# Attention block followed by a routed mixture-of-experts layer

A Trainium2 kernel in raw Bass, and a series of changes to it. Each change is traced through the code, then its result is given.

Each engine has its own program. A first loop over steps FIRST to LAST runs attention and routing for eight batches, and gpsimd scatters the resulting rows into `hs`, grouped by expert. A second loop over EFIRST to ELAST runs 24 expert tiles in groups of three, S with one 128-row block and B and C with two: gpsimd gathers rows into `xs` and weights into `raw`, tensor transposes and multiplies, scalar and vector make high and low halves, and gpsimd adds the scaled result into `out`. The numbers in `EX` place an instruction only within its own engine's program; a group adds 92 to them. Across engines the order comes from semaphore counts, and `Program.wait_ge` drops a wait whose count that engine has already passed.

## The inputs

The reference program's inputs, by name, type and shape:

~~~text
x: float32 [8, 256, 512]
ctx_2048: float32 [8, 256, 512]
_lenS2: int32 [8]
L0_xattn_w_q: float32 [512, 512]
L0_xattn_b_q: float32 [512]
L0_xattn_w_k: float32 [512, 512]
L0_xattn_b_k: float32 [512]
L0_xattn_w_v: float32 [512, 512]
L0_xattn_b_v: float32 [512]
L0_xattn_w_k_img: float32 [512, 512]
L0_xattn_b_k_img: float32 [512]
L0_xattn_w_v_img: float32 [512, 512]
L0_xattn_b_v_img: float32 [512]
L0_xattn_w_o: float32 [512, 512]
L0_xattn_b_o: float32 [512]
L0_xattn_g_q: float32 [512]
L0_xattn_g_k: float32 [512]
L0_xattn_g_k_img: float32 [512]
L0_ffn_router_weight: float32 [8, 512]
L0_ffn_router_bias: float32 [8]
L0_ffn_gate_up_proj: float32 [8, 512, 1024]
L0_ffn_gate_up_proj_bias: float32 [8, 1024]
L0_ffn_down_proj: float32 [8, 512, 512]
L0_ffn_down_proj_bias: float32 [8, 512]
~~~

## The kernel

This version passes the check below. Parts that the changes do not touch are left out, as marked.

~~~python
from collections import defaultdict
from contextlib import ExitStack
import numpy as np
import concourse.bass as bass
from concourse import mybir
F32 = mybir.dt.float32
F32R = mybir.dt.float32r
BF16 = mybir.dt.bfloat16
U32 = mybir.dt.uint32
I32 = mybir.dt.int32
ALU = mybir.AluOpType
ACT = mybir.ActivationFunctionType
AX = mybir.AxisListType.X
B = 8
S = 256
D = 512
NH = 16
HD = 32
C = 4
NE = 8
T = 2048
LN_EPS = 1e-5
RMS_EPS = 1e-6
SCALE = 1.0 / float(np.sqrt(np.float32(HD)))
ALPHA = 1.702
LIMIT = 7.0
NT = 24
BIG = 15
NS = 18
ER = 2048
RW = 521
SKIP = 4096
DUMP = NE * ER
FAR = 65536
GW = 2048
DW = 2056
KIND = "SBB" * 7 + "SBS"
def before(size):
    return [0] + [int(n) for n in np.cumsum([size[k] for k in KIND])]
BI = before({"B": 1, "S": 0})
SI = before({"B": 0, "S": 1})
RI = before({"B": 2, "S": 1})
UI = before({"B": 4, "S": 2})
def rows(i):
    return range(RI[i + 1] - RI[i])
def drained(u):
    i = next(i for i in range(NT) if u <= UI[i + 1])
    return u, 4 * BI[i] + (u - UI[i] if KIND[i] == "B" else 0)
SLOT = ["SBC"[i % 3] if KIND[i] == "B" else "S" for i in range(NT)]
GROUP = 92
EX = {
    "S": {
        "turn": -29, "u0": 6, "u1": 8, "act": 35, "down0": 58, "V.xl": -31, "V.gate0": -2, "V.gate1": 18, "V.sl": 32,
        "V.w0": -25, "V.w1": -10, "V.w2": 27, "A.xh": -35, "A.sig": 12, "A.sh": 34, "A.w0": -28, "A.w1": -17,
        "A.w2": 12, "A.sc0": 68, "G.x": -97, "G.w0": -49, "G.w1": -48, "G.w2": -13, "G.add": 52,
    },
    "B": {
        "turn": -15, "u0": 34, "u1": 39, "u2": 45, "u3": 53, "down0": 92, "down1": 99, "V.xl": 11, "V.gate0": 32,
        "V.gate1": 35, "V.gate2": 40, "V.gate3": 51, "V.act0": 36, "V.act1": 41, "V.act2": 56, "V.act3": 58,
        "V.al0": 44, "V.al1": 57, "V.al2": 70, "V.al3": 72, "V.w0": 8, "V.w1": 11, "V.w2": 52, "A.xh": -4,
        "A.us0": 43, "A.us1": 44, "A.us2": 56, "A.us3": 58, "A.ah0": 47, "A.ah1": 54, "A.ah2": 68, "A.ah3": 70,
        "A.w0": -6, "A.w1": 12, "A.w2": 49, "A.sc0": 92, "A.sc1": 96, "G.x": -66, "G.w0": -30, "G.w1": -16,
        "G.w2": 23, "G.add": 88,
    },
    "C": {
        "turn": 29, "u0": 63, "u1": 67, "u2": 71, "u3": 88, "down0": 104, "down1": 119, "V.xl": 31, "V.gate0": 59,
        "V.gate1": 70, "V.gate2": 73, "V.gate3": 86, "V.act0": 72, "V.act1": 79, "V.act2": 85, "V.act3": 89,
        "V.al0": 80, "V.al1": 85, "V.al2": 92, "V.al3": 94, "V.w0": 31, "V.w1": 34, "V.w2": 86, "A.xh": 21,
        "A.us0": 74, "A.us1": 77, "A.us2": 84, "A.us3": 90, "A.ah0": 80, "A.ah1": 85, "A.ah2": 92, "A.ah3": 95,
        "A.w0": 24, "A.w1": 37, "A.w2": 85, "A.sc0": 113, "A.sc1": 115, "G.x": -14, "G.w0": 7, "G.w1": 16, "G.w2": 45,
        "G.add": 116,
    },
}
def step(i, name):
    return EX[SLOT[i]][name] + GROUP * (i // 3) + (2 * GROUP // 3 if SLOT[i] == "S" and i % 3 else 0)
TILES = defaultdict(list)
for _i in range(NT):
    for _n in EX[SLOT[_i]]:
        TILES[step(_i, _n), _n].append(_i)
def tile_at(s, name):
    return TILES.get((s, name), ())
STEPS = [step(i, name) for i in range(NT) for name in EX[SLOT[i]]]
EFIRST = min(STEPS)
ELAST = max(STEPS) + 1
TURNS = [use for *_, use in sorted([(step(i, "turn"), 0, r, ("x", i, r)) for i in range(NT) for r in rows(i)]
                                   + [(step(i, "act"), 1, 0, ("s", i, 0)) for i in range(NT) if KIND[i] == "S"])]
PERIOD = 100
AT = {
    "x0": -25, "x1": -19, "k0": -14, "q0": -11, "k1": 4, "q1": 5, "v0": 30, "v1": 35, "hk0": -2, "hq0": 9, "hk1": 24,
    "hq1": 28, "peak0": 32, "peak1": 54, "peak2": 75, "peak3": 87, "m0": 37, "m1": 71, "m2": 82, "m3": 89, "prob0": 50,
    "prob1": 73, "prob2": 84, "prob3": 101, "val0": 55, "val1": 82, "val2": 89, "val3": 104, "o0": 122, "o1": 124,
# ... lines 92 to 103 left out
ONCE = {
    "A.w0": -74, "A.w1": -6, "A.w2": 4, "A.w3": 27, "V.w0": -41, "V.rows": -3, "V.first": 2, "V.w1": -1, "V.w2": 18,
    "V.gates": 102, "V.more": 58, "V.w3": 48, "fold": 13, "A.e0": 796, "V.e0": 795, "A.e1": 806, "V.e1": 810,
    "A.e2": 813, "V.e2": 825, "S.e": 766,
}
FIRST = min(list(AT.values()) + list(ONCE.values()))
LAST = max(AT.values()) + PERIOD * (B - 1) + 1
BANK = {"x0": 6, "x1": 6, "k0": 4, "q0": 5, "k1": 4, "q1": 5, "v0": 4, "v1": 5, "hk0": 6, "hq0": 6, "hk1": 6, "hq1": 6,
        "m0": 6, "val0": 7, "m1": 6, "val1": 7, "m2": 6, "val2": 7, "m3": 6, "val3": 7, "fold": 7,
        "o0": 4, "r0": 6, "o1": 5, "r1": 6, "router": 4, "rank": 5, "scores": 4, "bias0": 5, "bias1": 4}
BY_ACT = {"k0", "k1", "v0", "v1", "scores", "m0", "m1", "m2", "m3", "r0", "r1"}
def at(s, name):
    b, rest = divmod(s - AT[name], PERIOD)
    return (b,) if rest == 0 and 0 <= b < B else ()
USES = {k: sorted((AT[n] + PERIOD * b, i, n, b) for i, n in enumerate(BANK) if BANK[n] == k and n != "fold" for b in range(B)) for k in (4, 5, 6, 7)}
USES[7] = sorted(USES[7] + [(ONCE["fold"], list(BANK).index("fold"), "fold", 0)])
LOGITS = [(n, b) for _, _, n, b in sorted((AT[n] + PERIOD * b, n[4], n, b) for n in AT if n[:4] in ("peak", "prob") for b in range(B))]
PLACE = {(n, b): i for k in USES for i, (_, _, n, b) in enumerate(USES[k])}
def count(k, engine, n):
    return sum((name in BY_ACT) == (engine == "act") for _, _, name, _ in USES[k][:n])
class Program:
    def __init__(self, engine):
        self.engine = engine
        self.past = {}
    def wait_ge(self, semaphore, n):
        if n > self.past.get(id(semaphore), 0):
            self.engine.wait_ge(semaphore, n)
            self.past[id(semaphore)] = n
class Own:
    def __init__(self, program, semaphore):
        self.program = program
        self.semaphore = semaphore
        self.n = 0
    def done(self, instruction):
        instruction.then_inc(self.semaphore, 1)
        self.n += 1
    def wait(self):
        self.program.wait_ge(self.semaphore, self.n)
def program(nc, x, ctxT, wqkvo, bias, bvT, bd3, rwT, wga, wgb, wd, cst, sel4, cm, gb2, out):
    hs = nc.dram_tensor("hs", (DUMP + 1, RW), F32, kind="Internal").ap()
    with ExitStack() as top:
        named = {}
        def S_(name):
            if name not in named:
                named[name] = top.enter_context(nc.semaphore(name))
            return named[name]
        def sb(ctx, name, shape, dt=F32, side=None):
            return ctx.enter_context(nc.sbuf_tensor(name, shape, dt, side=side))
        quad = top.enter_context(nc.psum_tensor("quad", [128, 4, 512], F32))
        bank = [quad[:, j, :] for j in range(4)] + [top.enter_context(nc.psum_tensor(f"bank{i}", [128, 512], F32))[:] for i in range(4, 8)]
        def emptied(name, b):
            k, i = BANK[name], PLACE[name, b]
            engine = "act" if name in BY_ACT else "dve"
            return S_(f"bank{k}_{engine}"), count(k, engine, i + 1)
        def bank_free(P, name, b):
            i = PLACE[name, b]
            if i:
                P.wait_ge(*emptied(*USES[BANK[name]][i - 1][2:]))
        def quad_free(P, name, b):
            i = LOGITS.index((name, b))
            if i:
                last, b0 = LOGITS[i - 1]
                P.wait_ge(S_("peak_out") if last[:4] == "peak" else S_("prob"), 4 * b0 + int(last[4]) + 1)
        def bank_done(P, k):
            for engine in ("dve", "act"):
                P.wait_ge(S_(f"bank{k}_{engine}"), count(k, engine, len(USES[k])))
        ident = sb(top, "ident", [128, 128])
        tri = sb(top, "tri", [128, 128], BF16)
# ... lines 172 to 177 left out
        IOTA = cmt[:, 0:32].rearrange("p (t j e) -> p t j e", t=2, j=2)
        EBASE = cmt[:, 32:40]
        RB = cmt[:, 40:56]
        PIDX = cmt[:, 56:57]
        NL = cmt[0:24, 57:58]
        NL2 = cmt[0:2, 58:59]
        NLG = cmt[32:48, 57:58]
        PM8 = cmt[32:48, 59:60]
        PI = cmt[:, 60:60 + NT]
        M0 = cmt[:, 84:92]
        CEIL = cmt[:, 92:100]
        PAIRS = cmt[:, 100:108]
        LASTS = cmt[:, 108:116]
        TOK = cmt[:, 116:132]
        IR = cmt[:, 132:132 + 2 * NT].rearrange("p (i r) -> p i r", r=2)
# ... lines 193 to 208 left out
        Ei = sb(top, "Ei", [128, NT])
        ohE = sb(top, "ohE", [128, NT, NE])
        br = sb(top, "br", [128, 3 * D], F32R)
        gx = sb(top, "gx", [128, 2 * NT], U32)
        wx = sb(top, "wx", [128, NT], U32)
        ba = sb(top, "ba", [128, NT])
        ctx = ExitStack()
        WH = [sb(ctx, f"wh{i}", [128, C * D], F32R) for i in range(3)]
        WL = [sb(ctx, f"wl{i}", [128, C * D], F32R) for i in range(3)]
# ... lines 218 to 223 left out
        hn = sb(ctx, "hn", [128, D])
        WH.append(sb(ctx, "wh3", [128, C * D], F32R))
        WL.append(sb(ctx, "wl3", [128, C * D], F32R))
        gg = sb(ctx, "gg", [128, D])
        one2 = sb(ctx, "one2", [2, 128], F32R)
# ... lines 229 to 250 left out
        xb = [sb(ctx, f"xb{i}", [128, 2, D]) for i in range(2)]
        hr = [sb(ctx, f"hr{i}", [128, RW]) for i in range(2)]
        h2t = [sb(ctx, f"h2t{i}", [128, 512]) for i in range(2)]
        bds = sb(ctx, "bds", [24, D], F32R)
# ... lines 255 to 269 left out
        M = sb(ctx, "M", [128, 2, NE], BF16)
# ... lines 271 to 286 left out
        selr = pf[2][:]
        trir = xb[0][:, 1, 0:128]
        dump = hr[1][0:1, :]
        UNITS = ("k0", "q0", "k1", "q1", "v0", "v1")
        gbt = br[32:48, 0:2 * D]
        W = {"k": 0, "q": 1, "v": 2, "o": 3}
        wh = [sb(top, "eh0", [128, 3, GW], F32R)]
        wl = [sb(top, "el0", [128, 3, GW], F32R)]
        raw = [sb(top, f"raw{i}", [128, DW]) for i in range(3)]
        gb = [sb(top, f"gb{i}", [128, 8]) for i in range(2)]
        xs = [sb(top, f"xs{i}", [128, 2, RW]) for i in range(2)]
        xh = [sb(top, f"xh{i}", [128, C, S], F32R) for i in range(2)]
        xl = [sb(top, f"xl{i}", [128, C, S], F32R) for i in range(2)]
        ga = [sb(top, f"ga{i}", [128, S]) for i in range(3)]
        up = [sb(top, f"up{i}", [128, S]) for i in range(3)]
        sg = [sb(top, f"sg{i}", [128, S]) for i in range(3)]
        ah = [sb(top, f"ah{i}", [128, C, S], F32R) for i in range(2)]
        al = [sb(top, f"al{i}", [128, C, S], F32R) for i in range(2)]
        ys = [sb(top, f"ys{i}", [128, D]) for i in range(2)]
        ww = [sb(top, f"ww{i}", [128, 2]) for i in range(3)]
        pw = sb(top, "pw", [128, 2, NE])
        xs.append(sb(top, "xs2", [128, 2, RW]))
        oh16 = [sb(top, f"oh16{i}", [128, 128], F32R) for i in range(2)]
        b18 = sb(top, "b18", [128, NT, NS + 1])
        ohG = sb(top, "ohG", [128, NT, NS])
        pv = sb(top, "pv", [128, NT, NS])
        wh.append(sb(top, "eh1", [128, 3, GW], F32R))
        wl.append(sb(top, "el1", [128, 3, GW], F32R))
        gus = sb(top, "gus", [128, 2, D])
        sgs = sb(top, "sgs", [128, D])
        def xs_loads(i):
            return 16 * sum(len(rows(j)) for j in range(i % 3, i + 1, 3))
        def over_weights(P):
            P.wait_ge(S_("proj"), 6 * B)
            P.wait_ge(S_("ln_out"), 2 * B)
            P.wait_ge(S_("d_blank"), 32 * B)
        def over_attention(P):
            over_weights(P)
            P.wait_ge(S_("o_proj"), 2 * B)
        def over(P):
            over_attention(P)
            for k in range(4, 8):
                bank_done(P, k)
            P.wait_ge(S_("slots"), B)
            for t in range(2):
                P.wait_ge(S_(f"d_ob{t}"), 32 * B // 2)
                P.wait_ge(S_(f"d_sc{t}"), 32 * B)
        def tensor(e):
            P = Program(e)
            def three(o, lh, ll, rh, rl, more=False):
                n = len(lh)
                for c in range(n):
                    e.matmul(o, lh[c], rh[c], start=c == 0, stop=False)
                    e.matmul(o, lh[c], rl[c], start=False, stop=False)
                    done = e.matmul(o, ll[c], rh[c], start=False, stop=c == n - 1 and not more)
                return done
            def turn(o, src, n):
                for k in range(n):
                    done = e.transpose(o[:, k * 128:(k + 1) * 128], src[:, k * 128:(k + 1) * 128], ident[:])
                return done
            def turn_norm(b, t):
                P.wait_ge(S_("ln_out"), 2 * b + t + 1)
                P.wait_ge(S_("d_ident"), 16)
                bank_free(P, f"x{t}", b)
                turn(bank[6], hn, 4).then_inc(S_("n_turned"), 1)
            def project(b, i):
                name = UNITS[i]
# ... lines 354 to 375 left out
            def turn_head(b, i):
                u = 4 * b + i
                P.wait_ge(*emptied(UNITS[i], b))
                bank_free(P, "h" + UNITS[i], b)
                turn(bank[6], pf[u % 3], 4).then_inc(S_("h_turned"), 1)
            def peak(b, g):
                kh, qh = (kqh[i][b % 2] for i in range(2))
# ... lines 383 to 392 left out
            def turn_max(b, g):
                P.wait_ge(S_("peak_out"), 4 * b + g + 1)
                bank_free(P, f"m{g}", b)
                turn(bank[6], mx[:].rearrange("p t n -> p (t n)"), 2).then_inc(S_("m_turned"), 1)
            def probs(b, g):
                kh, qh = (kqh[i][b % 2] for i in range(2))
# ... lines 399 to 427 left out
            def fold_bias():
                P.wait_ge(S_("d_w3"), 16)
                P.wait_ge(S_("d_bv"), 16)
                bank_free(P, "fold", 0)
                for c in range(C):
                    done = e.matmul(bank[7], bvr[:, c * 128:(c + 1) * 128], wraw[1][:, c * D:(c + 1) * D], start=c == 0, stop=c == C - 1)
                done.then_inc(S_("bv_wo"), 1)
# ... lines 435 to 446 left out
            def turn_rows(b, t):
                P.wait_ge(S_("hr"), 2 * b + t + 1)
                bank_free(P, f"r{t}", b)
                turn(bank[6], hr[t], 4).then_inc(S_("r_turned"), 1)
            def router(b):
                for t in range(2):
# ... lines 453 to 471 left out
            def turn_scores(b):
                P.wait_ge(S_("score3"), b + 1)
                bank_free(P, "scores", b)
                for t in range(2):
                    done = e.transpose(bank[BANK["scores"]][0:24, t * 128:(t + 1) * 128], sc3[:, t, :, :].rearrange("p a e -> p (a e)"), ident[:])
                done.then_inc(S_("sc_turned"), 1)
            def add_bias(b, t):
                P.wait_ge(*emptied("scores", b))
                P.wait_ge(S_("bds"), 1)
                bank_free(P, f"bias{t}", b)
                e.matmul(bank[BANK[f"bias{t}"]], s3t[:, t * 128:(t + 1) * 128], bds[:], start=True, stop=True).then_inc(S_("biased"), 1)
            for s in range(FIRST, LAST):
# ... lines 484 to 505 left out
                        out_project(b, t)
                    for b in at(s, f"r{t}"):
                        turn_rows(b, t)
                for b in at(s, "router"):
                    router(b)
                for b in at(s, "rank"):
                    rank(b)
                for b in at(s, "scores"):
                    turn_scores(b)
                for t in range(2):
                    for b in at(s, f"bias{t}"):
                        add_bias(b, t)
            def turn_bank(use):
                u = TURNS.index(use)
                if u < 2:
                    bank_done(P, 4 + u)
                else:
                    kind, i, r = TURNS[u - 2]
                    P.wait_ge(*((S_("x_lo"), RI[i] + r + 1) if kind == "x" else (S_("s_lo"), SI[i] + 1)))
                return bank[4 + u % 2]
            def turn_x(i):
                for r in rows(i):
                    P.wait_ge(S_(f"d_xs{i % 3}"), xs_loads(i))
                    turn(turn_bank(("x", i, r)), xs[i % 3][:, r, :], 4).then_inc(S_("x_turned"), 1)
            def bank_of_tile(i, u):
                n = UI[i] + u
                P.wait_ge(S_("x_lo"), RI[i + 1])
                P.wait_ge(S_("e_lo0"), i + 1)
                P.wait_ge(S_("e_lo1"), i + 1)
                P.wait_ge(S_("prob"), 4 * B)
                if n >= 4:
                    by_vector, by_scalar = drained(n - 3)
                    P.wait_ge(S_("gate_in"), by_vector)
                    P.wait_ge(S_("up_in"), by_scalar)
                return bank[n % 4]
            def gate_up(i, m):
                p = i % 2
                k = bank_of_tile(i, m)
                for h in range(2):
                    o = k[:, h * 256:(h + 1) * 256]
                    for c in range(C):
                        off = (c % 2) * 1024 + h * 512 + m * 128
                        lh = wh[p][:, c // 2, off:off + 128]
                        ll = wl[p][:, c // 2, off:off + 128]
                        e.matmul(o, lh, xh[p][:, c, :], start=c == 0, stop=False)
# ... lines 551 to 566 left out
            def turn_act(i):
                P.wait_ge(S_("s_act"), SI[i] + 1)
                turn(turn_bank(("s", i, 0)), sgs, 4).then_inc(S_("s_turned"), 1)
            def down(i, r):
                p = i % 2
                n = RI[i] + r
                lh = [ah[p][:, c, r * 128:(r + 1) * 128] for c in range(C)]
                ll = [al[p][:, c, r * 128:(r + 1) * 128] for c in range(C)]
# ... lines 575 to 584 left out
            for s in range(EFIRST, ELAST):
                for i in tile_at(s, "turn"):
                    turn_x(i)
                for i in tile_at(s, "act"):
# ... lines 589 to 598 left out
        def vector(e):
            P = Program(e)
# ... lines 601 to 613 left out
            def norm(b, t):
                P.wait_ge(S_("ln_root"), b + 1)
                P.wait_ge(S_("n_turned"), 2 * b + t)
                own.wait()
                e.tensor_scalar(hn[:], xt[:, t, :], mv[:, t, 0:1], rs[:, t:t + 1], ALU.subtract, ALU.mult).then_inc(S_("ln_out"), 1)
            def norm_low(b, t):
                P.wait_ge(S_("n_hi"), 2 * b + t + 1)
                e.tensor_tensor(htl[:, :, t * 128:(t + 1) * 128], bank[6].rearrange("p (c n) -> p c n", c=4),
                                hth[:, :, t * 128:(t + 1) * 128].bitcast(F32), ALU.subtract).then_inc(emptied(f"x{t}", b)[0], 1)
            def weight_low(w):
                for c in range(C):
                    P.wait_ge(S_("w_hi"), C * w + c + 1)
                    p = slice(c * D, (c + 1) * D)
                    e.tensor_tensor(WL[w][:, p], wraw[w % 2][:, p], WH[w][:, p].bitcast(F32), ALU.subtract).then_inc(S_("w_lo"), 1)
# ... lines 628 to 692 left out
            def reduce_peak(b, g):
                n = 4 * b + g
                P.wait_ge(S_("peak"), n + 1)
                P.wait_ge(S_("m_turned"), n)
                P.wait_ge(S_("dve_own"), 1)
                e.tensor_reduce(mx[:].rearrange("p t (j k) -> p j t k", k=32)[:, :, :, g], quad[:].rearrange("p j (t n) -> p j t n", t=2),
                                AX, ALU.max, negate=True).then_inc(S_("peak_out"), 1)
            def divide(b, g):
                v = 4 * b + g
# ... lines 702 to 792 left out
            def add_base(b, t):
                P.wait_ge(S_("biased"), 2 * b + t + 1)
                e.tensor_tensor(xb[b % 2][:, t, :], bank[BANK[f"bias{t}"]], xb[b % 2][:, t, :], ALU.add).then_inc(emptied(f"bias{t}", b)[0], 1)
            def chain(instruction):
                own.done(instruction)
                own.wait()
            def tiles():
# ... lines 800 to 815 left out
                own.done(e.tensor_scalar(ends[:, 1:9], an[:], 2.0, None, ALU.mult))
                own.done(e.tensor_scalar(ends[:, 9:10], an[:, 7:8], 2.0, 2.0 * BIG, ALU.mult, ALU.max))
                own.done(e.tensor_tensor(cn[:], an[:], af[:], ALU.subtract))
                chain(e.tensor_tensor_scan(un[:], onef[:, 0:NE], sf[:], 0.0, ALU.mult, ALU.add))
                own.done(e.scalar_tensor_tensor(out=vb[:, 1:9], in0=cn[:], scalar=-256.0, in1=PAIRS, op0=ALU.mult, op1=ALU.add))
                chain(e.tensor_scalar(ends[:, 10:18], un[:], ends[:, 9:10], None, ALU.add))
                own.done(e.tensor_tensor(b18[:, :, 1:NS + 1], PI.unsqueeze(2).to_broadcast([128, NT, NS]),
                                         ends[:].unsqueeze(1).to_broadcast([128, NT, NS]), ALU.is_ge))
                chain(e.tensor_tensor(sf[:], ends[:, 10:18], sf[:], ALU.subtract))
                chain(e.tensor_tensor(sf[:], sf[:], uf[:], ALU.subtract))
                own.done(e.scalar_tensor_tensor(out=vb[:, 10:18], in0=sf[:], scalar=-128.0, in1=LASTS, op0=ALU.mult, op1=ALU.add))
                chain(e.tensor_tensor(ohG[:], b18[:, :, 0:NS], b18[:, :, 1:NS + 1], ALU.subtract))
                for n, v in ((0, vb), (1, vend)):
                    chain(e.tensor_tensor(pv[:], ohG[:], v[:].unsqueeze(1).to_broadcast([128, NT, NS]), ALU.mult))
                    chain(e.tensor_reduce(bv[:, n, :], pv[:], AX, ALU.add))
                chain(e.tensor_tensor(gr[:], IR, bv[:, 0, :].unsqueeze(2).to_broadcast([128, NT, 2]), ALU.add))
                chain(e.tensor_tensor(gf[:], gr[:], bv[:, 1, :].unsqueeze(2).to_broadcast([128, NT, 2]), ALU.is_ge))
                chain(e.scalar_tensor_tensor(out=gr[:], in0=gf[:], scalar=float(FAR), in1=gr[:], op0=ALU.mult, op1=ALU.add))
                chain(e.tensor_scalar(gr[:], gr[:], float(DUMP), None, ALU.min))
                e.tensor_copy(gx[:], gr[:].rearrange("p i r -> p (i r)")).then_inc(S_("gx_set"), 1)
                chain(e.tensor_tensor(ohE[:], ohG[:, :, 1:9], ohG[:, :, 10:18], ALU.add))
                chain(e.tensor_tensor(ohE[:, :, 0], ohE[:, :, 0], ohG[:, :, 0], ALU.add))
                chain(e.tensor_tensor(pv[:, :, 0:NE], ohE[:], cmt[:, 0:NE].unsqueeze(1).to_broadcast([128, NT, NE]), ALU.mult))
                chain(e.tensor_reduce(Ei[:], pv[:, :, 0:NE], AX, ALU.add))
                chain(e.tensor_scalar(gf[:, :, 0], Ei[:], 128.0, PIDX, ALU.mult, ALU.add))
                e.tensor_copy(wx[:], gf[:, :, 0]).then_inc(S_("wx_set"), 1)
            def split_low(i, part):
                p = i % 2
                if part == 1:
                    P.wait_ge(S_("d_raw1") if i else S_("d_first1"), 16 * max(i, 1))
                    if i > 1:
                        by_vector, by_scalar = drained(UI[i - 1])
# ... lines 848 to 857 left out
            for s in range(FIRST, LAST):
                for w in range(4):
                    if s == ONCE[f"V.w{w}"]:
                        weight_low(w)
                if s == ONCE["V.rows"]:
                    bias_rows()
                if s == ONCE["V.first"]:
# ... lines 865 to 882 left out
                for g in range(4):
                    for b in at(s, f"V.max{g}"):
                        reduce_peak(b, g)
                    for b in at(s, f"V.div{g}"):
# ... lines 887 to 893 left out
                    choose(b)
                for b in at(s, "V.weigh"):
                    weigh(b)
                for b in at(s, "V.place"):
                    place(b)
                    if b == B - 1:
                        tiles()
                for part in range(3):
                    if s == ONCE[f"V.e{part}"]:
                        split_low(0, part)
                for t in range(2):
                    for b in at(s, f"V.base{t}"):
                        add_base(b, t)
            def x_low(i):
                p = i % 2
                for r in rows(i):
                    P.wait_ge(S_("x_hi"), RI[i] + r + 1)
                    k = 4 + TURNS.index(("x", i, r)) % 2
                    e.tensor_tensor(xl[p][:, :, r * 128:(r + 1) * 128], bank[k].rearrange("p (c n) -> p c n", c=4),
                                    xh[p][:, :, r * 128:(r + 1) * 128].bitcast(F32), ALU.subtract).then_inc(S_("x_lo"), 1)
                n = len(rows(i))
                P.wait_ge(S_(f"d_xs{i % 3}"), xs_loads(i))
                e.tensor_copy(ti[:, 2 * i:2 * i + n], xs[i % 3][:, 0:n, 520]).then_inc(S_("ti"), 1)
                e.tensor_tensor(pw[:, 0:n, :], xs[i % 3][:, 0:n, 512:520], ohE[:, i, :].unsqueeze(1).to_broadcast([128, n, NE]),
                                ALU.mult).then_inc(S_("pw"), 1)
                if KIND[i] == "S":
                    if i == 0:
                        over(P)
                    P.wait_ge(S_("gate_up"), UI[i - 6] + 2 if i >= 6 else 0)
                    e.tensor_scalar(oh16[SI[i] % 2][32:48, :], Ei[32:48, i:i + 1].to_broadcast([16, 128]), PM8, None,
                                    ALU.is_equal).then_inc(S_("oh16"), 1)
                P.wait_ge(S_("pw"), i + 1)
                P.wait_ge(S_("scaled"), RI[max(i - 2, 0)])
                e.tensor_reduce(ww[i % 3][:, 0:n], pw[:, 0:n, :], AX, ALU.add).then_inc(S_("ww"), 1)
                P.wait_ge(S_("ww"), i + 1)
            def gate(i, m):
                n = C * BI[i] + m
                u = UI[i] + m
                q = n % 3
                P.wait_ge(S_("gate_up"), u + 1)
                P.wait_ge(S_("gb_set"), i + 1)
                P.wait_ge(S_("glu"), n - 2)
                e.tensor_scalar(ga[q][:], bank[u % 4][:, 0:256], gb[i % 2][:, m:m + 1], LIMIT, ALU.add, ALU.min).then_inc(S_("gate_in"), 1)
            def activate(n):
                q = n % 3
                i = BI.index(n // C + 1) - 1
                P.wait_ge(S_("up_in"), n + 1)
                P.wait_ge(S_("gate_in"), UI[i] + n % C + 1)
                chain(e.tensor_scalar(up[q][:], up[q][:], LIMIT, -LIMIT, ALU.min, ALU.max))
                chain(e.scalar_tensor_tensor(out=up[q][:], in0=up[q][:], scalar=1.0, in1=ga[q][:], op0=ALU.add, op1=ALU.mult))
                P.wait_ge(S_("sigm"), n + 1)
                e.tensor_tensor(sg[q][:], up[q][:], sg[q][:], ALU.mult).then_inc(S_("glu"), 1)
            def activate_low(n):
                m = n % C
                p = (BI.index(n // C + 1) - 1) % 2
                P.wait_ge(S_("act_hi"), n + 1)
                e.tensor_tensor(al[p][:, m, :], sg[n % 3][:], ah[p][:, m, :].bitcast(F32), ALU.subtract).then_inc(S_("act_lo"), 1)
            def gates(i):
                u = UI[i]
                P.wait_ge(S_("gate_up"), u + 1)
                P.wait_ge(S_("s_act"), SI[i])
                e.tensor_scalar(gus[:, 0, :], bank[u % 4], LIMIT, None, ALU.min).then_inc(S_("gate_in"), 1)
            def ups(i):
                u = UI[i] + 1
                P.wait_ge(S_("gate_up"), u + 1)
                e.tensor_scalar(gus[:, 1, :], bank[u % 4], LIMIT, -LIMIT, ALU.min, ALU.max).then_inc(S_("gate_in"), 1)
                P.wait_ge(S_("gate_in"), u + 1)
                chain(e.scalar_tensor_tensor(out=gus[:, 1, :], in0=gus[:, 1, :], scalar=1.0, in1=gus[:, 0, :], op0=ALU.add, op1=ALU.mult))
                P.wait_ge(S_("s_sigm"), SI[i] + 1)
                e.tensor_tensor(sgs[:], gus[:, 1, :], sgs[:], ALU.mult).then_inc(S_("s_act"), 1)
            def turned_low(i):
                p = i % 2
                k = 4 + TURNS.index(("s", i, 0)) % 2
                P.wait_ge(S_("s_hi"), SI[i] + 1)
                e.tensor_tensor(al[p][:, :, 0:128], bank[k].rearrange("p (c n) -> p c n", c=4),
                                ah[p][:, :, 0:128].bitcast(F32), ALU.subtract).then_inc(S_("s_lo"), 1)
# ... lines 970 to 990 left out
        def scalar(e):
            P = Program(e)
            def norm_high(b, t):
                P.wait_ge(S_("n_turned"), 2 * b + t + 1)
                P.wait_ge(S_("proj"), 6 * (b - 1) + 4)
                e.activation(hth[:, :, t * 128:(t + 1) * 128], bank[6].rearrange("p (c n) -> p c n", c=4), ACT.Copy).then_inc(S_("n_hi"), 1)
            def weight_high(w):
                for c in range(C):
                    P.wait_ge(S_(f"d_w{w}" if w else f"d_w0{c}"), 16)
                    p = slice(c * D, (c + 1) * D)
                    e.activation(WH[w][:, p], wraw[w % 2][:, p], ACT.Copy).then_inc(S_("w_hi"), 1)
            def context_high(b):
                P.wait_ge(S_("d_c"), 16 * (b + 1))
                P.wait_ge(S_("proj"), 6 * b)
                e.activation(cth[:], cr[:], ACT.Copy).then_inc(S_("ctx_hi"), 1)
            def square(b, i):
                P.wait_ge(S_("proj"), 6 * b + i + 1)
                P.wait_ge(S_("root"), 4 * (b - 1) + i + 1)
                P.wait_ge(S_("squared"), 4 * b + i - 1)
                e.activation(sqj[i % 2][:], bank[BANK[UNITS[i]]], ACT.Square, scale=float(1.0 / np.sqrt(D)), accum_out=ss[i][:]).then_inc(S_("squared"), 1)
            def normalise(b, i):
                u = 4 * b + i
                P.wait_ge(S_("root"), u + 1)
                P.wait_ge(S_("sel_set"), 1)
                P.wait_ge(S_("h_turned"), u - 2)
                e.activation(pf[u % 3][:], bank[BANK[UNITS[i]]], ACT.Copy, scale=sr[i][:, 0:1]).then_inc(emptied(UNITS[i], b)[0], 1)
            def head_high(b, i):
                t = i // 2
                P.wait_ge(S_("h_turned"), 4 * b + i + 1)
                P.wait_ge(S_("logit"), 4 * (b - 1))
                e.activation(kqh[i % 2][b % 2][:, :, t * 128:(t + 1) * 128], bank[6].rearrange("p (c n) -> p c n", c=4),
                             ACT.Copy).then_inc(S_("h_hi"), 1)
            def value_copy(b, t):
                P.wait_ge(S_("proj"), 6 * b + 5 + t)
                P.wait_ge(S_("value"), 4 * (b - 1))
                e.activation(vt[b % 2][:, t * D:(t + 1) * D], bank[BANK[f"v{t}"]], ACT.Copy).then_inc(emptied(f"v{t}", b)[0], 1)
            def max_copy(b, g):
                P.wait_ge(S_("m_turned"), 4 * b + g + 1)
                P.wait_ge(S_("logit"), 4 * b + g - 1)
                e.activation(nm[g % 2][:], bank[6][:, 0:256], ACT.Copy).then_inc(emptied(f"m{g}", b)[0], 1)
# ... lines 1031 to 1038 left out
            def out_high(b, g):
                v = 4 * b + g
                P.wait_ge(*emptied(f"val{g}", b))
                P.wait_ge(S_("o_proj"), 2 * b)
                P.wait_ge(S_("bo_set"), 1)
                e.activation(oh_[:, g, :], of[v % 2][:], ACT.Copy).then_inc(S_("o_hi"), 1)
            def row_copy(b, t):
                P.wait_ge(S_("r_turned"), 2 * b + t + 1)
                P.wait_ge(S_("logits"), b)
                e.activation(h2t[t][:], bank[6], ACT.Copy).then_inc(emptied(f"r{t}", b)[0], 1)
            def split_high(i, part):
                p = i % 2
                P.wait_ge(S_(f"d_raw{part}") if i else S_(f"d_first{part}"), 16 * max(i, 1))
                P.wait_ge(*((S_("gate_up"), UI[max(i - 1, 0)]) if part < 2 else (S_("down"), RI[max(i - 1, 0)])))
                if i == 0:
                    over_weights(P)
# ... lines 1055 to 1098 left out
            def x_high(i):
                p = i % 2
                for r in rows(i):
                    P.wait_ge(S_("x_turned"), RI[i] + r + 1)
                    P.wait_ge(S_("gate_up"), UI[max(i - 1, 0)])
                    k = 4 + TURNS.index(("x", i, r)) % 2
                    e.activation(xh[p][:, :, r * 128:(r + 1) * 128], bank[k].rearrange("p (c n) -> p c n", c=4),
                                 ACT.Copy).then_inc(S_("x_hi"), 1)
# ... lines 1107 to 1115 left out
            def act_high(n):
                m = n % C
                i = BI.index(n // C + 1) - 1
                P.wait_ge(S_("glu"), n + 1)
                P.wait_ge(S_("down"), RI[max(i - 1, 0)])
                e.activation(ah[i % 2][:, m, :], sg[n % 3][:], ACT.Copy).then_inc(S_("act_hi"), 1)
            def sigmoid(i):
                P.wait_ge(S_("gate_in"), UI[i] + 1)
                P.wait_ge(S_("s_turned"), SI[i])
                e.activation(sgs[:], gus[:, 0, :], ACT.Sigmoid, scale=ALPHA).then_inc(S_("s_sigm"), 1)
            def turned_high(i):
                p = i % 2
                k = 4 + TURNS.index(("s", i, 0)) % 2
                P.wait_ge(S_("s_turned"), SI[i] + 1)
                P.wait_ge(S_("down"), RI[max(i - 1, 0)])
                e.activation(ah[p][:, :, 0:128], bank[k].rearrange("p (c n) -> p c n", c=4), ACT.Copy).then_inc(S_("s_hi"), 1)
            def scale_rows(i, r):
                n = RI[i] + r
                P.wait_ge(S_("down"), n + 1)
                P.wait_ge(S_("ww"), i + 1)
                P.wait_ge(S_(f"d_add{n % 2}"), 16 * (n // 2))
                e.activation(ys[n % 2][:], bank[6 + n % 2], ACT.Copy, scale=ww[i % 3][:, r:r + 1]).then_inc(S_("scaled"), 1)
# ... lines 1138 to 1156 left out
        def gpsimd(e):
            P = Program(e)
# ... lines 1159 to 1163 left out
            def root(dst, var, tmp, eps, exponent, sem):
                own.done(e.tensor_scalar(tmp, var, eps, None, ALU.add))
                own.wait()
                e.tensor_tensor(dst, tmp, exponent, ALU.pow).then_inc(sem, 1)
            def context_low(b):
                P.wait_ge(S_("ctx_hi"), b + 1)
                P.wait_ge(S_("proj"), 6 * b)
                e.tensor_tensor(ctl[:], cr[:], cth[:].bitcast(F32), ALU.subtract).then_inc(S_("ctx_lo"), 1)
            for s in range(FIRST, LAST):
# ... lines 1173 to 1185 left out
                    for b in at(s, f"G.ol{g}"):
                        v = 4 * b + g
                        P.wait_ge(S_("o_hi"), v + 1)
                        P.wait_ge(S_("o_proj"), 2 * b)
                        e.tensor_tensor(ol_[:, g, :], of[v % 2][:], oh_[:, g, :].bitcast(F32), ALU.subtract).then_inc(S_("o_lo"), 1)
                for t in range(2):
                    for b in at(s, f"G.root2_{t}"):
                        P.wait_ge(S_("var2"), 2 * b + t + 1)
                        root(rsB[t][:], mvB[t][:, 1:2], veB[t][:], LN_EPS, half[:, 0:1], S_("root2"))
                for b in at(s, "G.slots"):
                    P.wait_ge(S_("slots"), b + 1)
                    P.wait_ge(S_("weighed"), 2 * b + 2)
                    P.wait_ge(S_("d_blank"), 32 * (b + 1))
                    for t in range(2):
                        P.wait_ge(S_("hr"), 2 * b + t + 1)
                        for j in range(2):
                            n = 2 * t + j
                            e.indirect_dma_start(
                                hs, bass.IndirectOffsetOnAxis(ap=si[b % 2][:, n:n + 1], axis=0), hr[t][:], None).then_inc(S_(f"d_sc{t}"), 16)
            def fetch_x(i):
                P.wait_ge(S_("gx_set"), 1)
                P.wait_ge(S_("x_turned"), RI[max(i - 2, 0)])
                P.wait_ge(S_("pw"), i - 2)
                over_attention(P)
                P.wait_ge(S_("d_dump"), 16)
                for t in range(2):
                    P.wait_ge(S_(f"d_sc{t}"), 32 * B)
                for r in rows(i):
                    e.indirect_dma_start(xs[i % 3][:, r, :], None, hs, bass.IndirectOffsetOnAxis(ap=gx[:, 2 * i + r:2 * i + r + 1], axis=0)
                                         ).then_inc(S_(f"d_xs{i % 3}"), 16)
            def fetch_w(i, part):
                src = (wga, wgb, wd)[part]
                n = DW if part == 1 else GW
                P.wait_ge(S_("wx_set"), 1)
                P.wait_ge(S_(f"e_lo{part}"), i)
                e.indirect_dma_start(raw[part][:, 0:n], None, src, bass.IndirectOffsetOnAxis(ap=wx[:, i:i + 1], axis=0)
                                     ).then_inc(S_(f"d_raw{part}"), 16)
            def add_rows(i):
                P.wait_ge(S_("ti"), i + 1)
                for t in range(2):
                    P.wait_ge(S_(f"d_ob{t}"), 32 * B // 2)
                P.wait_ge(S_("d_add0"), 16 * ((RI[i] + 1) // 2))
                P.wait_ge(S_("d_add1"), 16 * (RI[i] // 2))
                for r in rows(i):
                    n = RI[i] + r
                    P.wait_ge(S_("scaled"), n + 1)
                    e.indirect_dma_start(
                        out, bass.IndirectOffsetOnAxis(ap=ti[:, 2 * i + r:2 * i + r + 1], axis=0), ys[n % 2][:], None,
                        bounds_check=T - 1, oob_is_err=False, compute_op=ALU.add).then_inc(S_(f"d_add{n % 2}"), 16)
            for s in range(EFIRST, ELAST):
                for i in tile_at(s, "G.x"):
# ... lines 1237 to 1243 left out
        def sync(e):
            P = Program(e)
            def load_x(b):
                P.wait_ge(S_("ln_out"), 2 * b)
                e.dma_start(xt[:], x[b * S:(b + 1) * S, :].rearrange("(t p) d -> p t d", p=128)).then_inc(S_("d_x"), 16)
            def load_context(b):
                P.wait_ge(S_("ctx_lo"), b)
                e.dma_start(cr[:], ctxT[b]).then_inc(S_("d_c"), 16)
            def load_weight(w):
                if w >= 2:
                    P.wait_ge(S_("w_lo"), C * (w - 1))
                e.dma_start(wraw[w % 2], wqkvo[w]).then_inc(S_(f"d_w{w}"), 16)
# ... lines 1256 to 1285 left out
            P.wait_ge(S_("dump_set"), 1)
            e.dma_start(hs[DUMP:DUMP + 1, :], dump).then_inc(S_("d_dump"), 16)
            for s in range(FIRST, LAST):
                for b in at(s, "S.load"):
# ... lines 1290 to 1292 left out
                for b in at(s, "S.blank"):
                    P.wait_ge(S_("w_hi"), 4)
                    for t in range(2):
                        r0 = b * S + t * 128
                        e.dma_start(hs[0:DUMP, :].rearrange("(e n) w -> e n w", e=NE)[:, r0:r0 + 128, :].rearrange("e p w -> p e w"),
                                    WH[0][:, 0:RW].bitcast(F32).unsqueeze(1).to_broadcast([128, NE, RW])).then_inc(S_("d_blank"), 16)
                for b in at(s, "S.resid"):
                    load_residual(b)
# ... lines 1301 to 1305 left out
                for t in range(2):
                    for b in at(s, f"S.out{t}"):
                        P.wait_ge(*emptied(f"bias{t}", b))
                        e.dma_start(out[b * S + t * 128:b * S + (t + 1) * 128, :], xb[b % 2][:, t, :]).then_inc(S_(f"d_ob{b % 2}"), 16)
            P.wait_ge(S_("d_add0"), 16 * ((RI[NT] + 1) // 2))
            P.wait_ge(S_("d_add1"), 16 * (RI[NT] // 2))
            for t in range(2):
                P.wait_ge(S_(f"d_ob{t}"), 32 * B // 2)
# ... lines 1314 to 1319 left out
def constants():
# ... lines 1321 to 1325 left out
    cm[:, 0:32] = np.tile(np.arange(8), 4)
# ... lines 1327 to 1341 left out
    cm[:, 132:] = p[:, None] + np.repeat(128 * first, 2)[None, :] + np.tile([0, 128], NT)[None, :]
# ... lines 1343 to 1346 left out
def kernel(**inputs):
# ... lines 1348 to 1354 left out
    cm[:, 40:56] = np.tile(g[f + "router_bias"], 2)[None, :]
# ... lines 1356 to 1378 left out
    args = [nc.dram_tensor(k, v.shape, _mybir.dt.from_np(v.dtype), kind="ExternalInput").ap() for k, v in arrays.items()]
    args.append(nc.dram_tensor("out_0", (T, D), _mybir.dt.float32, kind="ExternalOutput").ap())
# ... lines 1381 to 1384 left out
~~~

## The check

Each version is built for the chip and then run in the instruction-level simulator with its race detector on. The run must end, and the outputs must be finite and agree with the reference within bounds. A version can fail by a data race (a PSUM bank conflict among them), a semaphore race, a deadlock, NaN or inf, wrong values, a read of memory that it has not written, or a refusal by the build. The simulator fills memory that was never written with NaN and refuses most reads of bytes that still belong to an earlier tile.

## Change 1, to the kernel above

~~~diff
--- before.py
+++ after.py
@@ -1204,8 +1204,8 @@
                                 hs, bass.IndirectOffsetOnAxis(ap=si[b % 2][:, n:n + 1], axis=0), hr[t][:], None).then_inc(S_(f"d_sc{t}"), 16)
             def fetch_x(i):
                 P.wait_ge(S_("gx_set"), 1)
-                P.wait_ge(S_("x_turned"), RI[max(i - 2, 0)])
-                P.wait_ge(S_("pw"), i - 2)
+                P.wait_ge(S_("x_turned"), RI[max(i - 1, 0)])
+                P.wait_ge(S_("pw"), i - 1)
                 over_attention(P)
                 P.wait_ge(S_("d_dump"), 16)
                 for t in range(2):
~~~

In `fetch_x`, the two waits that precede the gather into `xs[i % 3]` now ask for `x_turned` and `pw` one tile further on, through tile i - 2 instead of i - 3. Two things are to be checked: whether the gpsimd program can reach both counts without needing anything it issues after that `fetch_x`, and whether the waits still cover every read of `xs[i % 3]` by tile i - 3.

Tile 3's `fetch_x` stands at gpsimd step -5 and asks for `x_turned` >= RI[2] = 3 and `pw` >= 2. Tile 1 supplies both, at tensor step -15 and vector step 11; vector's `split_low` parts at 8 and 11 use weights gathered at -30 and -16. In later groups the next gpsimd work is the previous B tile's `add_rows` at -4, first needed by scalar's `scale_rows` of a C tile at 21. A B tile's fetch, at 26, needs the C tile's turn at 29 and `x_low` at 31, whose rows left at -14; the weights issued next, at 43, are split from scalar step 64. A C tile's fetch at -14 needs the S tile's steps -29 and -31. No circle forms.

Tile i - 3 reads `xs[i % 3]` in its transposes, in the copy to `ti` and in the product `pw`. The two counts cover tiles 0 to i - 2. The Trainium skill's page "PSUM — Partial Sum Buffer" says matmuls complete in program order and vector's queue is strict FIFO, so the copy, ahead of the product, is covered too.

Verdict: it passes the check.

Result: the version passed the check.

## Change 2, on top of change 1

~~~diff
--- before.py
+++ after.py
@@ -52,14 +52,14 @@
     "S": {
         "turn": -29, "u0": 6, "u1": 8, "act": 35, "down0": 58, "V.xl": -31, "V.gate0": -2, "V.gate1": 18, "V.sl": 32,
         "V.w0": -25, "V.w1": -10, "V.w2": 27, "A.xh": -35, "A.sig": 12, "A.sh": 34, "A.w0": -28, "A.w1": -17,
-        "A.w2": 12, "A.sc0": 68, "G.x": -97, "G.w0": -49, "G.w1": -48, "G.w2": -13, "G.add": 52,
+        "A.w2": 12, "A.sc0": 68, "G.x": -83, "G.w0": -49, "G.w1": -48, "G.w2": -13, "G.add": 52,
     },
     "B": {
         "turn": -15, "u0": 34, "u1": 39, "u2": 45, "u3": 53, "down0": 92, "down1": 99, "V.xl": 11, "V.gate0": 32,
         "V.gate1": 35, "V.gate2": 40, "V.gate3": 51, "V.act0": 36, "V.act1": 41, "V.act2": 56, "V.act3": 58,
         "V.al0": 44, "V.al1": 57, "V.al2": 70, "V.al3": 72, "V.w0": 8, "V.w1": 11, "V.w2": 52, "A.xh": -4,
         "A.us0": 43, "A.us1": 44, "A.us2": 56, "A.us3": 58, "A.ah0": 47, "A.ah1": 54, "A.ah2": 68, "A.ah3": 70,
-        "A.w0": -6, "A.w1": 12, "A.w2": 49, "A.sc0": 92, "A.sc1": 96, "G.x": -66, "G.w0": -30, "G.w1": -16,
+        "A.w0": -6, "A.w1": 12, "A.w2": 49, "A.sc0": 92, "A.sc1": 96, "G.x": -52, "G.w0": -30, "G.w1": -16,
         "G.w2": 23, "G.add": 88,
     },
     "C": {
@@ -67,7 +67,7 @@
         "V.gate1": 70, "V.gate2": 73, "V.gate3": 86, "V.act0": 72, "V.act1": 79, "V.act2": 85, "V.act3": 89,
         "V.al0": 80, "V.al1": 85, "V.al2": 92, "V.al3": 94, "V.w0": 31, "V.w1": 34, "V.w2": 86, "A.xh": 21,
         "A.us0": 74, "A.us1": 77, "A.us2": 84, "A.us3": 90, "A.ah0": 80, "A.ah1": 85, "A.ah2": 92, "A.ah3": 95,
-        "A.w0": 24, "A.w1": 37, "A.w2": 85, "A.sc0": 113, "A.sc1": 115, "G.x": -14, "G.w0": 7, "G.w1": 16, "G.w2": 45,
+        "A.w0": 24, "A.w1": 37, "A.w2": 85, "A.sc0": 113, "A.sc1": 115, "G.x": 0, "G.w0": 7, "G.w1": 16, "G.w2": 45,
         "G.add": 116,
     },
 }
@@ -315,7 +315,7 @@
         gus = sb(top, "gus", [128, 2, D])
         sgs = sb(top, "sgs", [128, D])
         def xs_loads(i):
-            return 16 * sum(len(rows(j)) for j in range(i % 3, i + 1, 3))
+            return 16 * sum(len(rows(j)) for j in range(i % 2, i + 1, 2))
         def over_weights(P):
             P.wait_ge(S_("proj"), 6 * B)
             P.wait_ge(S_("ln_out"), 2 * B)
@@ -524,9 +524,10 @@
                     P.wait_ge(*((S_("x_lo"), RI[i] + r + 1) if kind == "x" else (S_("s_lo"), SI[i] + 1)))
                 return bank[4 + u % 2]
             def turn_x(i):
+                p = i % 2
                 for r in rows(i):
-                    P.wait_ge(S_(f"d_xs{i % 3}"), xs_loads(i))
-                    turn(turn_bank(("x", i, r)), xs[i % 3][:, r, :], 4).then_inc(S_("x_turned"), 1)
+                    P.wait_ge(S_(f"d_xs{p}"), xs_loads(i))
+                    turn(turn_bank(("x", i, r)), xs[p][:, r, :], 4).then_inc(S_("x_turned"), 1)
             def bank_of_tile(i, u):
                 n = UI[i] + u
                 P.wait_ge(S_("x_lo"), RI[i + 1])
@@ -912,9 +913,9 @@
                     e.tensor_tensor(xl[p][:, :, r * 128:(r + 1) * 128], bank[k].rearrange("p (c n) -> p c n", c=4),
                                     xh[p][:, :, r * 128:(r + 1) * 128].bitcast(F32), ALU.subtract).then_inc(S_("x_lo"), 1)
                 n = len(rows(i))
-                P.wait_ge(S_(f"d_xs{i % 3}"), xs_loads(i))
-                e.tensor_copy(ti[:, 2 * i:2 * i + n], xs[i % 3][:, 0:n, 520]).then_inc(S_("ti"), 1)
-                e.tensor_tensor(pw[:, 0:n, :], xs[i % 3][:, 0:n, 512:520], ohE[:, i, :].unsqueeze(1).to_broadcast([128, n, NE]),
+                P.wait_ge(S_(f"d_xs{p}"), xs_loads(i))
+                e.tensor_copy(ti[:, 2 * i:2 * i + n], xs[p][:, 0:n, 520]).then_inc(S_("ti"), 1)
+                e.tensor_tensor(pw[:, 0:n, :], xs[p][:, 0:n, 512:520], ohE[:, i, :].unsqueeze(1).to_broadcast([128, n, NE]),
                                 ALU.mult).then_inc(S_("pw"), 1)
                 if KIND[i] == "S":
                     if i == 0:
@@ -1211,8 +1212,8 @@
                 for t in range(2):
                     P.wait_ge(S_(f"d_sc{t}"), 32 * B)
                 for r in rows(i):
-                    e.indirect_dma_start(xs[i % 3][:, r, :], None, hs, bass.IndirectOffsetOnAxis(ap=gx[:, 2 * i + r:2 * i + r + 1], axis=0)
-                                         ).then_inc(S_(f"d_xs{i % 3}"), 16)
+                    e.indirect_dma_start(xs[i % 2][:, r, :], None, hs, bass.IndirectOffsetOnAxis(ap=gx[:, 2 * i + r:2 * i + r + 1], axis=0)
+                                         ).then_inc(S_(f"d_xs{i % 2}"), 16)
             def fetch_w(i, part):
                 src = (wga, wgb, wd)[part]
                 n = DW if part == 1 else GW
~~~

The gathered rows now alternate between `xs[0]` and `xs[1]`, with `d_xs` and `xs_loads` counted modulo two, and every `G.x` moves 14 steps later; `xs2` stays allocated. Two things are to be checked: whether the `x_turned` and `pw` waits in `fetch_x` cover all reads of `xs[i % 2]` by tile i - 2, and whether the new gpsimd order leaves no cycle of waits.

Before it writes `xs[i % 2]`, `fetch_x(i)` waits for `x_turned` >= RI[i - 1] and `pw` >= i - 1. These count every transposed row and every `pw` product of tiles 0 to i - 2, and the copy to `ti` stands ahead of the product in vector's FIFO. For tile 3 they are 3 and 2, which include tile 1. The same waits hold tile i + 2 off `d_xs{i % 2}` until tile i has been read, so `xs_loads(2)` = 16 + 32 = 48 is met only by all of tile 2.

Fetches now stand at -83, -52, 0, 9 and 40, in index order. The C fetch at 0 passes the S tile's `G.w2` and the previous B tile's `G.add`; they need vector step -6, scalar 4 and tensor 7, while C rows are first turned at tensor 29. The S fetch at 9 also passes `G.w0` at 7, which needs vector 8, and itself needs vector 11; its rows are turned at 63. The B fetch passes nothing and needs steps 29 and 31, fed by the C fetch at 0. No wait turns back on a later fetch.

Verdict: it passes the check.

Result: the version passed the check.

## Change 3, to the kernel above

~~~diff
--- before.py
+++ after.py
@@ -59,7 +59,7 @@
         "V.gate1": 35, "V.gate2": 40, "V.gate3": 51, "V.act0": 36, "V.act1": 41, "V.act2": 56, "V.act3": 58,
         "V.al0": 44, "V.al1": 57, "V.al2": 70, "V.al3": 72, "V.w0": 8, "V.w1": 11, "V.w2": 52, "A.xh": -4,
         "A.us0": 43, "A.us1": 44, "A.us2": 56, "A.us3": 58, "A.ah0": 47, "A.ah1": 54, "A.ah2": 68, "A.ah3": 70,
-        "A.w0": -6, "A.w1": 12, "A.w2": 49, "A.sc0": 92, "A.sc1": 96, "G.x": -66, "G.w0": -30, "G.w1": -16,
+        "A.w0": -6, "A.w1": 12, "A.w2": 49, "A.sc0": 92, "A.sc1": 96, "G.x": -52, "G.w0": -30, "G.w1": -16,
         "G.w2": 23, "G.add": 88,
     },
     "C": {
@@ -67,7 +67,7 @@
         "V.gate1": 70, "V.gate2": 73, "V.gate3": 86, "V.act0": 72, "V.act1": 79, "V.act2": 85, "V.act3": 89,
         "V.al0": 80, "V.al1": 85, "V.al2": 92, "V.al3": 94, "V.w0": 31, "V.w1": 34, "V.w2": 86, "A.xh": 21,
         "A.us0": 74, "A.us1": 77, "A.us2": 84, "A.us3": 90, "A.ah0": 80, "A.ah1": 85, "A.ah2": 92, "A.ah3": 95,
-        "A.w0": 24, "A.w1": 37, "A.w2": 85, "A.sc0": 113, "A.sc1": 115, "G.x": -14, "G.w0": 7, "G.w1": 16, "G.w2": 45,
+        "A.w0": 24, "A.w1": 37, "A.w2": 85, "A.sc0": 113, "A.sc1": 115, "G.x": 0, "G.w0": 7, "G.w1": 16, "G.w2": 45,
         "G.add": 116,
     },
 }
~~~

The `G.x` entries of slots B and C move 14 steps later, to -52 and 0, while slot S keeps -97 and `xs` keeps three buffers. Two things are to be checked: whether the gpsimd program still has no cycle of waits where a C tile's `fetch_x` now follows the next S tile's, and whether each `fetch_x` still waits for the last reads of `xs[i % 3]`.

No other gpsimd entry of any group falls between -66 and -52, so the B fetch keeps its place in the order. The C fetch at 0 passes three entries: the S tile's `G.w2` at -13, the next S tile's `G.x` at -5 and the previous B tile's `G.add` at -4. The first waits for `e_lo2` from the previous C tile, vector step -6. The second waits for `x_turned` and `pw` of this group's S tile, tensor -29 and vector -31. The third waits for `scaled`, scalar step 4 behind tensor step 7. The C rows are first needed at tensor 29, scalar 21 and vector 31, all further on, so none of the three waits for them.

`fetch_x(i)` asks for `x_turned` >= RI[i - 2] and `pw` >= i - 2, which cover the transposes and vector reads of tiles 0 to i - 3. Tile 5 comes after tile 6: it needs 5 and 3, and gpsimd has already waited for 6 and 4. `Program.wait_ge` emits nothing there, and the counts only grow, so tile 2's reads of `xs[2]` are over.

Verdict: it passes the check.

Result: the version passed the check.

## Change 4, to the kernel above

~~~diff
--- before.py
+++ after.py
@@ -67,7 +67,7 @@
         "V.gate1": 70, "V.gate2": 73, "V.gate3": 86, "V.act0": 72, "V.act1": 79, "V.act2": 85, "V.act3": 89,
         "V.al0": 80, "V.al1": 85, "V.al2": 92, "V.al3": 94, "V.w0": 31, "V.w1": 34, "V.w2": 86, "A.xh": 21,
         "A.us0": 74, "A.us1": 77, "A.us2": 84, "A.us3": 90, "A.ah0": 80, "A.ah1": 85, "A.ah2": 92, "A.ah3": 95,
-        "A.w0": 24, "A.w1": 37, "A.w2": 85, "A.sc0": 113, "A.sc1": 115, "G.x": -14, "G.w0": 7, "G.w1": 16, "G.w2": 45,
+        "A.w0": 24, "A.w1": 37, "A.w2": 85, "A.sc0": 113, "A.sc1": 115, "G.x": 0, "G.w0": 7, "G.w1": 16, "G.w2": 45,
         "G.add": 116,
     },
 }
~~~

The `G.x` entry of slot C moves from -14 to 0, so gpsimd issues a C tile's `fetch_x` after the next S tile's at -5. Two things are to be checked: whether the waits and counts of `fetch_x` hold when tiles are fetched out of index order, and whether nothing gpsimd now waits for ahead of the C tile's fetch depends on that fetch.

Gpsimd now fetches tiles in the order 0, 1, 3, 2, 4, 6, 5. Buffer and semaphore follow `i % 3`, so tiles 2, 5 and 8 still use `xs[2]` and `d_xs2` in that order, with counts 32, 64 and 96, and tiles 3 and 6 touch only index 0. Tile 5 needs `x_turned` >= RI[3] = 5 and `pw` >= 3 for tile 2's reads; tile 6, fetched first, has already waited for 6 and 4. The 64 on `d_xs2` means all of tile 5, because `fetch_x(8)` waits for `x_turned` >= RI[6] = 10, which includes tile 5's turns.

Ahead of tile 5's fetch at step 92 now stand `fetch_w(3, 2)` at 79, `fetch_x(6)` at 87 and `add_rows(1)` at 88. They wait for tile 2's third weight split at vector 86, for tile 3 at tensor 63 and vector 61, and for `scaled` >= 3 from scalar 96 behind `down(1, 1)` at tensor 99. Tile 5's rows enter at scalar 113, tensor 121 and vector 123, after each of those places, so no wait ahead of the fetch depends on it.

Verdict: it passes the check.

Result: the version passed the check.

## Change 5, on top of change 2

~~~diff
--- before.py
+++ after.py
@@ -305,7 +305,6 @@
         ys = [sb(top, f"ys{i}", [128, D]) for i in range(2)]
         ww = [sb(top, f"ww{i}", [128, 2]) for i in range(3)]
         pw = sb(top, "pw", [128, 2, NE])
-        xs.append(sb(top, "xs2", [128, 2, RW]))
         oh16 = [sb(top, f"oh16{i}", [128, 128], F32R) for i in range(2)]
         b18 = sb(top, "b18", [128, NT, NS + 1])
         ohG = sb(top, "ohG", [128, NT, NS])
@@ -315,7 +314,7 @@
         gus = sb(top, "gus", [128, 2, D])
         sgs = sb(top, "sgs", [128, D])
         def xs_loads(i):
-            return 16 * sum(len(rows(j)) for j in range(i % 2, i + 1, 2))
+            return 16 * sum(len(rows(j)) for j in range(i % 3, i + 1, 3))
         def over_weights(P):
             P.wait_ge(S_("proj"), 6 * B)
             P.wait_ge(S_("ln_out"), 2 * B)
~~~

The allocation of `xs2` is removed, and `xs_loads` again sums every third tile, while the buffers and `d_xs` semaphores are indexed by `i % 2`. Two things are to be checked: whether each count from `xs_loads` is met on `d_xs{i % 2}` exactly when all rows of tile i have landed, and whether the buffers allocated after `pw` are written only once the attention buffers beneath them are dead.

`d_xs0` counts the gathers of the even tiles. Tile 0 adds 16. `fetch_x(2)` then issues two gathers, one per row, with no wait between them, and they take the semaphore to 32 and to 48. `xs_loads(2)` sums `range(2, 3, 3)`, tile 2 alone, and returns 32.

So `turn_x(2)` waits for `d_xs0` >= 32, which is tile 0 plus half of tile 2. The second row carries the same 32, and `Program.wait_ge` drops it. The Trainium skill's page "DMA: Bandwidth & Descriptors" states that two transfers in flight on one semaphore fill each other's count, so the wait can pass with either row missing, and the transposes can read `xs[0]` before both rows of tile 2 have landed in it. This is a semaphore race. Tile 3 holds another fault: its 32 on `d_xs1` was reached by tile 1. Tensor meets tile 2 first, at step 29 against 63.

At the second place, `oh16` and `gus` are first written in `x_low(0)` and `gates(0)`, behind `over(P)`; `b18`, `ohG` and `pv` are written earlier, in `tiles()`, part of which is left out, but the race stands wherever the moved buffers lie.

Verdict: it fails with a semaphore race.

Result: the version failed with a semaphore race.

~~~text
SemaphoreRace: PE (I-4062) waits for semaphore $141 d_xs0 >= 32, which can be met by Pool (I-11413) (incremented it to 32) and also by Pool (I-11416) (incremented it to 48): on hardware the wait may pass after either.
~~~
